# A change to a kernel

A Trainium2 kernel in Tile. Each change is traced through the code before it is run; then its result is given, and at the end why.

## The inputs

The reference program's inputs, by name, type and shape:

~~~text
x: float32 [2, 256, 256]
ctx_1024: float32 [2, 4096, 256]
mask_BxS2_bk0: bool [2, 4096]
mask_BxS2_ik0: int32 [2, 4096]
L0_xattn_Wq: float32 [256, 256]
L0_xattn_bq: float32 [256]
L0_xattn_Wk: float32 [256, 256]
L0_xattn_bk: float32 [256]
L0_xattn_Wv: float32 [256, 256]
L0_xattn_bv: float32 [256]
L0_xattn_Wo: float32 [256, 256]
L0_xattn_bo: float32 [256]
L0_attn_scale1: float32 [256]
L0_attn_scale2: float32 [256]
L0_attn_gamma: float32 [256]
L0_attn_qkv_w: float32 [768, 256]
L0_attn_proj_w: float32 [256, 256]
L0_attn_proj_b: float32 [256]
L0_attn_conv1_w: float32 [512, 256]
L0_attn_conv1_b: float32 [512]
L0_attn_conv2_w: float32 [256, 512]
L0_attn_conv2_b: float32 [256]
L0_ffn_w1_w: float32 [1024, 256]
L0_ffn_w1_s: float32 [1024]
L0_ffn_w2_w: float32 [1024, 256]
L0_ffn_w2_s: float32 [1024]
L0_ffn_h1_w: float32 [1024, 1024]
L0_ffn_h1_s: float32 [1024]
L0_ffn_h2_w: float32 [1024, 1024]
L0_ffn_h2_s: float32 [1024]
L0_ffn_w3_w: float32 [256, 1024]
L0_ffn_w3_s: float32 [256]
L1_xattn_Wq: float32 [256, 256]
L1_xattn_bq: float32 [256]
L1_xattn_Wk: float32 [256, 256]
L1_xattn_bk: float32 [256]
L1_xattn_Wv: float32 [256, 256]
L1_xattn_bv: float32 [256]
L1_attn_Wq: float32 [256, 256]
L1_attn_Wk: float32 [256, 256]
L1_attn_Wv: float32 [256, 256]
L1_attn_gamma: float32 [1]
L1_ffn_gate_w: float32 [8, 256]
L1_ffn_w_gate: float32 [8, 128, 256]
L1_ffn_w_up: float32 [8, 128, 256]
L1_ffn_w_down: float32 [8, 256, 128]
L2_xattn_Wq: float32 [256, 256]
L2_xattn_bq: float32 [256]
L2_xattn_Wk: float32 [256, 256]
L2_xattn_bk: float32 [256]
L2_xattn_Wv: float32 [256, 256]
L2_xattn_bv: float32 [256]
L2_attn_W_k: float32 [256, 256]
L2_attn_W_v: float32 [256, 256]
L2_attn_W_o: float32 [256, 256]
L2_ffn_router_w: float32 [256, 8]
L2_ffn_router_b: float32 [8]
L2_ffn_routed_w1: float32 [8, 256, 128]
L2_ffn_routed_w3: float32 [8, 256, 128]
L2_ffn_routed_w2: float32 [8, 128, 256]
L2_ffn_shared_w1: float32 [2, 256, 128]
L2_ffn_shared_w3: float32 [2, 256, 128]
L2_ffn_shared_w2: float32 [2, 128, 256]
L3_xattn_q_w: float32 [256, 256]
L3_xattn_q_b: float32 [256]
L3_xattn_k_w: float32 [256, 256]
L3_xattn_k_b: float32 [256]
L3_xattn_v_w: float32 [256, 256]
L3_xattn_v_b: float32 [256]
L3_attn_Wq: float32 [256, 256]
L3_attn_Wk: float32 [256, 256]
L3_attn_Wv: float32 [512, 256]
L3_attn_Wg: float32 [512, 256]
L3_attn_Wo: float32 [256, 512]
L3_attn_gnorm_w: float32 [128]
L3_ffn_wq: float32 [256, 256]
L3_ffn_bq: float32 [256]
L3_ffn_wk: float32 [256, 256]
L3_ffn_bk: float32 [256]
L3_ffn_wv: float32 [256, 256]
L3_ffn_bv: float32 [256]
L3_ffn_wo: float32 [256, 256]
L3_ffn_bo: float32 [256]
L3_ffn_ln1_g: float32 [256]
L3_ffn_ln1_b: float32 [256]
L3_ffn_ln2_g: float32 [256]
L3_ffn_ln2_b: float32 [256]
L3_ffn_wr: float32 [256, 8]
L3_ffn_w1: float32 [8, 256, 1024]
L3_ffn_b1: float32 [8, 1024]
L3_ffn_w2: float32 [8, 1024, 256]
L3_ffn_b2: float32 [8, 256]
~~~

## The kernel

This version passes the check below. Parts that the changes do not touch are left out, as marked.

~~~python
from contextlib import ExitStack
from functools import partial
import numpy as np
import concourse.bacc as bacc
import concourse.bass as bass
import concourse.tile as tile
from concourse import mybir
from concourse.bass_utils import run_bass_kernel_spmd
F32 = mybir.dt.float32
F32R = mybir.dt.float32r
BF16 = mybir.dt.bfloat16
U8 = mybir.dt.uint8
I32 = mybir.dt.int32
AF = mybir.ActivationFunctionType
ALU = mybir.AluOpType
AX = mybir.AxisListType
PSUM = bass.MemoryType.PSUM
DRAM = bass.MemoryType.DRAM
P = 128
B, S, D, L = 2, 256, 256, 4096
NTOK = B * S
NT = NTOK // P
QT = S // P
HEADS, HD = 16, 16
STRIP = 32
SLOT = 2048
BIG = 1.0e30
LEAST = -3.0e38
KEY_PARTS = (0, 1, 2, 0, 1, 0)
QUERY_PARTS = (0, 0, 0, 1, 1, 2)
STACK = 6 * HD
def rows128(m):
    r, n = m.shape
    return m.reshape(r // P, P, n).transpose(1, 0, 2)
def half_swapped(w):
    return np.roll(w.reshape(4, 2, 32, -1), 1, axis=1).reshape(w.shape)
def experts(w):
    return w.transpose(1, 0, 2).reshape(w.shape[1], -1)
def _slots():
    s = []
    def slot(*parts):
        s.append(parts)
    def cut(key, i):
        return lambda a: rows128(a[key].T)[:, :, i * 256 : (i + 1) * 256]
# ... lines 45 to 121 left out
SLOTS = _slots()
def _parts():
    places = {}
    for i, parts in enumerate(SLOTS):
        at = 0
        for name, r, n, _ in parts:
            places[name] = (i, at, r, n)
            at += r * n
    return places
PART_AT = _parts()
COLS = [
# ... lines 133 to 156 left out
ROWS = [
# ... lines 158 to 180 left out
    slot = np.broadcast_to(p.astype(np.float32), (P, P))
# ... lines 182 to 201 left out
def _places(sizes):
    at, places = 0, {}
    for name, n in sizes:
        places[name] = (at, n)
        at += n
    return places, at
COL_AT, NCOL = _places([(n, k) for n, k, _ in COLS])
ROW_AT, NROW = _places([(n, k) for n, k, _ in ROWS])
CONST_AT, NCONST = _places([(n, c.shape[1]) for n, c in _consts()])
def host_arrays(a):
    w = np.zeros((len(SLOTS), P, SLOT), np.float32)
    for i, parts in enumerate(SLOTS):
        at = 0
# ... lines 215 to 218 left out
    for name, k, layout in COLS:
        v = layout(a)
        cols[:, COL_AT[name][0] : COL_AT[name][0] + k] = v.reshape(k, P).T if v.ndim == 1 else v.reshape(P, k)
    ctx = a["ctx_1024"].reshape(B * L, D)
    return {
# ... lines 224 to 233 left out
def run(steps):
    for _ in steps:
        pass
class Pair:
    def __init__(self, h, l):
        self.h, self.l = h, l
    def __getitem__(self, k):
        return Pair(self.h[k], self.l[k])
    def rearrange(self, *a, **k):
        return Pair(self.h.rearrange(*a, **k), self.l.rearrange(*a, **k))
    def to_broadcast(self, shape):
        return Pair(self.h.to_broadcast(shape), self.l.to_broadcast(shape))
class Weight:
    def __init__(self, k, name):
        self.k, self.name = k, name
        self.slot, self.at, self.r, self.n = PART_AT[name]
        self.got = {}
    def __call__(self, c, lo=0, hi=None):
        a, b = c * self.n + lo, c * self.n + (self.n if hi is None else hi)
        i = a // 512
        assert (b - 1) // 512 == i
        if i not in self.got:
            self.got[i] = self.k.load_weight(self.slot, self.at + i * 512)
        return self.got[i][:, a - i * 512 : b - i * 512]
def f32(ap):
    return ap.bitcast(F32)
CLASSES = {
    "big": (4096, 12),
    "ctx": (4096, 4),
    "t4": (4096, 5),
    "pt": (4096, 2),
    "w": (4096, 11),
    "t2": (2176, 9),
    "raw": (2048, 3),
    "fill": (4096, 4),
    "fv": (2176, 3),
}
SIZE = {F32: 4, F32R: 4, BF16: 2, U8: 1, I32: 4}
class Perceiver:
    def __init__(self, ctx, tc, ins, out):
        self.tc, self.nc, self.ins, self.out = tc, tc.nc, ins, out
        self.n = 0
        pool = lambda name, **k: ctx.enter_context(tc.tile_pool(name=name, **k))
        self.pools = {c: pool(c, bufs=n) for c, (_, n) in CLASSES.items()}
        self.fix = pool("fix", bufs=1)
        self.xp = pool("x", bufs=2)
        self.rowp = pool("row", bufs=3)
        self.sm = pool("small", bufs=2)
        self.ps = {c: pool(f"ps_{c}", bufs=n, space=PSUM) for c, n in (("mm", 4), ("tp", 2), ("acc", 1), ("fill", 1))}
        self.dram = pool("dram", bufs=1, space=DRAM)
        self.flip, self.gate = 0, None
        self.wts = {}
    def t(self, pool, shape, tag, dt=F32, **k):
        self.n += 1
        return pool.tile(shape, dt, tag=tag, name=f"{tag}_{self.n}", **k)
    def tile(self, cls, shape, dt=F32):
        assert int(np.prod(shape[1:])) * SIZE[dt] <= CLASSES[cls][0], (cls, shape)
        return self.t(self.pools[cls], shape, cls, dt)
    def small(self, shape, tag, dt=F32, **k):
        return self.t(self.sm, shape, tag, dt, **k)
    def pair(self, cls, n=512):
        t = self.tile(cls, [P, 2, n], F32R)
        return Pair(t[:, 0, :], t[:, 1, :])
    def psum(self, cls="mm"):
        return self.t(self.ps[cls], [P, 512], cls)
    def psum2(self, cls="mm"):
        return self.psum(cls).rearrange("p (t d) -> p t d", t=2)
    def weight(self, name):
        if name not in self.wts:
            self.wts[name] = Weight(self, name)
        return self.wts[name]
    def load_weight(self, slot, at):
        raw = self.tile("raw", [P, 512])
        self.nc.sync.dma_start(raw, self.ins["w"][slot, :, at : at + 512])
        w = self.pair("w")
        self.split(w, raw)
        return w
    def col(self, name, i=0, n=1):
        at = COL_AT[name][0] + i
        return self.cols[:, at : at + n]
    def col_pair(self, name, i=0, n=1):
        at = COL_AT[name][0] + i
        return self.colp[:, at : at + n]
    def row(self, name, at=0, n=None):
        a, size = ROW_AT[name]
        n = n or size
        r = self.tile("t2", [P, n]) if n > 256 else self.t(self.rowp, [P, n], "row")
        load = self.nc.sync.dma_start(r, self.ins["rows"][0:1, a + at : a + at + n].to_broadcast([P, n]))
        if self.gate:
            self.after(load)
        return r
    def const(self, name, dst=None, at=0, n=None):
        a, size = CONST_AT[name]
        n = n or size
        c = self.t(self.fix, [P, n], f"c_{name}") if dst is None else dst
        load = self.nc.sync.dma_start(c, self.ins["consts"][:, a + at : a + at + n])
        if dst is not None:
            self.after(load)
        return c
    def after(self, inst, gate=None):
        gate = gate or self.gate
        self.tc.add_manual_dep(inst.ins, gate.ins.name, mybir.DependencyInfo(mybir.DependencyClass.Sync, mybir.DependencyReason.DATA), reason="not before its stage")
    def copy(self, out, in_):
        self.flip ^= 1
        if self.flip:
            self.nc.vector.tensor_copy(out, in_)
        else:
            self.nc.scalar.copy(out, in_)
    def split(self, dst, src, low=None):
        self.nc.scalar.copy(dst.h, src)
        (low or self.nc.gpsimd).tensor_tensor(dst.l, src, f32(dst.h), ALU.subtract)
    def split_v(self, dst, src):
        self.nc.vector.tensor_copy(dst.h, src)
        self.nc.gpsimd.tensor_tensor(dst.l, src, f32(dst.h), ALU.subtract)
    def split_ps(self, dst, ps, bias=None, scale=None):
        nc = self.nc
        if bias is not None:
            nc.scalar.activation(dst.h, ps, AF.Identity, bias=bias)
            nc.vector.scalar_tensor_tensor(dst.l, ps, bias, f32(dst.h), ALU.add, ALU.subtract)
        elif scale is not None:
            nc.scalar.activation(dst.h, ps, AF.Identity, scale=scale)
            nc.vector.scalar_tensor_tensor(dst.l, ps, scale, f32(dst.h), ALU.mult, ALU.subtract)
        else:
            nc.scalar.copy(dst.h, ps)
            nc.vector.tensor_tensor(dst.l, ps, f32(dst.h), ALU.subtract)
    def mm3(self, ps, a, b, start=True, stop=True, shared=False):
        mm = partial(self.nc.tensor.matmul, skip_group_check=shared)
        mm(ps, lhsT=a.h, rhs=b.h, start=start, stop=False)
        mm(ps, lhsT=a.h, rhs=b.l, start=False, stop=False)
        mm(ps, lhsT=a.l, rhs=b.h, start=False, stop=stop)
    def chain(self, ps, terms):
        for i, (a, b) in enumerate(terms):
            self.mm3(ps, a, b, i == 0, i == len(terms) - 1)
    def proj_t(self, ps, w, xT, m):
        self.chain(ps, [(w(c, m * P, (m + 1) * P), x) for c, x in enumerate(xT)])
    def proj(self, ps, xT, t, w, lo=0, hi=None):
        self.chain(ps, [(x[:, t * P : (t + 1) * P], w(c, lo, hi)) for c, x in enumerate(xT)])
    def proj_both(self, xT, w):
        ps = self.psum2()
        for t in range(QT):
            self.proj(ps[:, t, :], xT, t, w)
        return ps
    def power(self, out, in_, n):
        self.nc.gpsimd.tensor_tensor(out, in_, self.mhalf[:, :n], ALU.pow)
    def layernorm(self, x):
# ... lines 379 to 388 left out
        xn = self.tile("t2", [P, QT, D])
# ... lines 390 to 392 left out
    def transposed(self, x, n=2, cls="t4", scale=None, bias=None):
        nc = self.nc
        out = []
        for c0 in range(0, n, 2):
            ps = self.psum2()
            for c in range(2):
                for i in range(QT):
                    nc.tensor.transpose(ps[:, c, i * P : (i + 1) * P], x[i][:, (c0 + c) * P : (c0 + c + 1) * P], self.eye)
            xT = self.pair(cls).rearrange("p (c n) -> p c n", c=2)
            if scale is None:
                self.split_ps(xT, ps)
            elif bias is None:
                for c in range(2):
                    self.split_ps(xT[:, c, :], ps[:, c, :], scale=self.col(scale, c0 + c))
            else:
                u = self.tile("t2", [P, 2, S])
                for c in range(2):
                    nc.vector.tensor_scalar(u[:, c, :], ps[:, c, :], self.col(scale, c0 + c), self.col(bias, c0 + c), ALU.mult, ALU.add)
                self.split(xT, u)
            out += [xT[:, 0, :], xT[:, 1, :]]
        return out
    @staticmethod
    def tiles(x):
        return [x[:, t, :] for t in range(QT)]
    def normed_t(self, x):
        return self.transposed(self.tiles(self.layernorm(x)))
    def proj_t_all(self, w, xT, bias=None, scale=None):
        out = self.pair("t4").rearrange("p (c n) -> p c n", c=2)
        ps = self.psum2()
        for m in range(2):
            self.proj_t(ps[:, m, :], w, xT, m)
            if bias is not None:
                self.split_ps(out[:, m, :], ps[:, m, :], bias=self.col(bias, m))
        if bias is None:
            self.split_ps(out, ps, scale=scale)
        return [out[:, 0, :], out[:, 1, :]]
    @staticmethod
    def both(r):
        return r.unsqueeze(1).to_broadcast([P, 2, r.shape[1]])
    def new_x(self, b):
        return self.t(self.xp, [P, QT, D], f"x{b}")
    def add_row(self, x, row):
        xb = self.tile("t2", [P, QT, D])
        self.nc.gpsimd.tensor_tensor(xb, x, self.both(row), ALU.add)
        return xb
    def context_t(self, at):
        out = []
        for c in range(2):
            raw = self.tile("raw", [P, 512])
            self.nc.sync.dma_start(raw, self.ins["ctxT"][c * P : (c + 1) * P, at : at + 512])
            out.append(self.pair("ctx"))
            self.split(out[c], raw)
        return out
    def x_queries(self, b, pre, scale):
# ... lines 447 to 450 left out
        ps = self.psum()
        self.chain(ps[0:1, :S], [(self.col_pair(f"{pre}.bk", c), qT[c]) for c in range(2)])
        qrow = self.tile("t2", [1, S])
        nc.vector.tensor_scalar(qrow, ps[0:1, :S], scale, None, ALU.mult)
        ps = self.psum()
# ... lines 456 to 460 left out
    def x_scores(self, b, queries, masked=False):
# ... lines 462 to 465 left out
        for k in range(8):
            at = b * L + k * 512
            cT = self.context_t(at)
            if masked:
                gone = self.tile("t2", [P, 512], U8)
                nc.sync.dma_start(gone, self.ins["keep"][b : b + 1, k * 512 : (k + 1) * 512].to_broadcast([P, 512]))
                nc.vector.tensor_scalar(gone, gone, 0.0, None, ALU.is_equal)
            if k % 2 == 0:
                s.append([self.tile("big", [P, 2, 512]) for q in range(QT)])
# ... lines 475 to 498 left out
    def x_values(self, b, s):
        nc = self.nc
        acc = self.psum2("acc")
        for k in range(0, L // P, 2):
            at = b * L + k * P
            raw = self.tile("raw", [P, 2, D])
# ... lines 505 to 519 left out
        return [oT[:, 0, :], oT[:, 1, :]]
    def scaled_plus(self, b, ps, ri, xb):
        y = self.new_x(b)
        for t in range(QT):
            self.nc.vector.scalar_tensor_tensor(y[:, t, :], ps[:, t, :], ri[:, t : t + 1], xb[:, t, :], ALU.mult, ALU.add)
        self.x[b] = y
    def x_plain_out(self, b, pre, oT, ri):
        xb = self.add_row(self.x[b], self.row(f"{pre}.bv"))
        self.scaled_plus(b, self.proj_both(oT, self.weight(f"{pre}.wv")), ri, xb)
    def x0_bias(self):
        ps = self.psum()
        self.chain(ps[:, :D], [(self.col_pair("x0.bv", c).to_broadcast([P, P]), self.weight("x0.wo")(c)) for c in range(2)])
        bo = self.t(self.fix, [P, D], "x0_bo")
        self.nc.vector.tensor_add(bo, ps[:, :D], self.row("x0.bo"))
        self.bo = bo
    def x0_out(self, b, oT, ri):
        xb = self.add_row(self.x[b], self.bo)
        cT = self.proj_t_all(self.weight("x0.wv"), oT)
        self.scaled_plus(b, self.proj_both(cT, self.weight("x0.wo")), ri, xb)
    def rmsnorm_t(self, x, scale):
        nc = self.nc
        ss = self.small([P, QT], "ss")
        xr = self.tile("t2", [P, QT, D])
        for i in range(QT):
            nc.scalar.activation(xr[:, i, :], x[:, i, :], AF.Square, accum_out=ss[:, i : i + 1])
        rn = self.small([P, QT], "rn")
        self.power(rn, ss, QT)
        for i in range(QT):
            nc.vector.tensor_scalar(xr[:, i, :], x[:, i, :], rn[:, i : i + 1], 256.0**0.5 + 1e-6, ALU.mult, ALU.mult)
        return self.transposed(self.tiles(xr), scale=scale)
    def a0(self, b):
# ... lines 551 to 557 left out
        ps = self.psum2()
        for m in range(2):
            self.proj_t(ps[:, m, :], wq, xrT, m)
        sq = self.tile("t2", [P, 2, S])
        nc.scalar.activation(sq, ps, AF.Square)
        qT = self.tile("t2", [P, 2, S])
        nc.scalar.activation(qT, sq, AF.Exp, scale=-0.5)
        kx = self.tile("t2", [P, QT, D])
        v = self.tile("t2", [P, QT, 2, P])
        for i in range(QT):
            ps = self.psum()
            self.proj(ps, xrT, i, wkv)
            sq = self.tile("t2", [P, 256])
# ... lines 571 to 573 left out
        kv = self.tile("t2", [P, 2, 256])
# ... lines 575 to 584 left out
        o = self.tile("t2", [P, QT, D])
# ... lines 586 to 600 left out
        ps = self.proj_both(oT, proj)
        y = self.tile("t2", [P, QT, D])
        u = self.tile("t2", [P, QT, D])
# ... lines 604 to 608 left out
        for m in range(4):
# ... lines 610 to 613 left out
            g = self.tile("t2", [P, S])
# ... lines 615 to 617 left out
        base = self.tile("t2", [P, QT, D])
        nc.gpsimd.tensor_tensor(base, x, y, ALU.add)
        ps = self.proj_both(hT, conv2)
        u = self.tile("t2", [P, QT, D])
# ... lines 622 to 625 left out
    def f0_in(self, b, h):
        nc = self.nc
        w1, w2 = self.weight("f0.w1"), self.weight("f0.w2")
        xnT = self.normed_t(self.x[b])
        for m in range(8):
# ... lines 631 to 633 left out
            g = self.tile("t2", [P, 2, S])
# ... lines 635 to 639 left out
    def f0_mid(self, h, name, classes):
        nc = self.nc
        out = []
        for i in range(4):
# ... lines 644 to 648 left out
            for m in range(2):
                g = self.tile("t2", [P, NTOK])
# ... lines 651 to 655 left out
    def f0_out(self, b, h):
        nc = self.nc
        ps = self.proj_both([x[:, b * S : (b + 1) * S] for x in h], self.weight("f0.w3"))
        u = self.tile("t2", [P, QT, D])
        nc.vector.tensor_mul(u, ps, self.both(self.row("f0.w3")))
        y = self.new_x(b)
        nc.gpsimd.tensor_tensor(y, u, self.x[b], ALU.add)
        self.x[b] = y
    def a1(self, b):
# ... lines 665 to 672 left out
        base = self.tile("t2", [P, QT, D])
        nc.gpsimd.tensor_tensor(base, self.x[b], xn, ALU.add)
        ps = self.psum2()
# ... lines 676 to 678 left out
        nc.vector.tensor_reduce(nm, ps, axis=AX.X, op=ALU.max, negate=True)
        p = self.tile("t2", [P, QT, S])
# ... lines 681 to 686 left out
        ps = self.psum2()
        for t in range(QT):
            self.chain(ps[:, t, :], [(pT[s][:, t * P : (t + 1) * P], h[:, s, :]) for s in range(2)])
        y = self.new_x(b)
        u = self.tile("t2", [P, QT, D])
        for t in range(QT):
            nc.vector.tensor_scalar(u[:, t, :], ps[:, t, :], ri[:, t : t + 1], gamma, ALU.mult, ALU.mult)
        nc.gpsimd.tensor_tensor(y, u, base, ALU.add)
        self.x[b] = y
    def logits(self, xT, gate, bias=None):
        nc = self.nc
        ps = self.psum()
        self.chain(ps[:8, :S], [(self.col_pair(gate, 8 * c, 8), xT[c]) for c in range(2)])
        lgT = self.tile("t2", [8, S])
        nc.scalar.copy(lgT, ps[:8, :S])
        ps = self.psum()[:, : QT * 8].rearrange("p (t e) -> p t e", t=QT)
# ... lines 703 to 705 left out
        if bias is None:
            nc.vector.tensor_copy(lg, ps)
        else:
            nc.vector.tensor_add(lg, ps, bias.unsqueeze(1).to_broadcast([P, QT, 8]))
        return lg
    @staticmethod
    def wide(v):
        return v.unsqueeze(2).to_broadcast([P, v.shape[1], 8])
    def first_max(self, v, tag):
        nc, n = self.nc, v.shape[1]
        mx = self.small([P, n], f"fm_{tag}")
        nc.vector.reduce_max(mx, v, axis=AX.X)
        at = self.small([P, n, 8], "fm_at")
        nc.vector.tensor_tensor(at, v, self.wide(mx), ALU.is_equal)
        nc.vector.tensor_mul(at, at, self.first.unsqueeze(1).to_broadcast([P, n, 8]))
        most = self.small([P, n], "fm_most")
        nc.vector.reduce_max(most, at, axis=AX.X)
        hot = self.small([P, n, 8], f"fm_hot_{tag}")
        nc.vector.tensor_tensor(hot, at, self.wide(most), ALU.is_equal)
        return mx, hot
    def without(self, v, hot):
        out = self.small([P, v.shape[1], 8], "without")
        self.nc.vector.scalar_tensor_tensor(
            out.rearrange("p t e -> p (t e)"), hot.rearrange("p t e -> p (t e)"), -BIG, v.rearrange("p t e -> p (t e)"), ALU.mult, ALU.add
        )
        return out
    def f1_gates(self, b):
        nc = self.nc
        xnT = self.normed_t(self.x[b])
        top, hot = self.first_max(self.logits(xnT, "f1.gate"), "a")
        rw = self.small([P, QT], "rw")
        nc.scalar.activation(rw, top, AF.Sigmoid)
        g8 = self.small([P, QT, 8], "g8")
        nc.vector.tensor_mul(g8, hot, self.wide(rw))
        return xnT, g8
    def f1_up(self, xnT, g8):
        nc = self.nc
        wg, wu = self.weight("f1.wg"), self.weight("f1.wu")
        hs = [self.tile("big", [P, 8 * P]) for t in range(QT)]
        for q in range(2):
            for t in range(QT):
                psg, psu = self.psum(), self.psum()
                self.proj(psg, xnT, t, wg, q * 512, (q + 1) * 512)
                self.proj(psu, xnT, t, wu, q * 512, (q + 1) * 512)
                g = self.tile("t2", [P, 512])
                for j in range(4):
                    e, s = 4 * q + j, slice(j * P, (j + 1) * P)
                    ge = g8[:, t, e : e + 1]
                    nc.scalar.activation(g[:, s], psg[:, s], AF.Silu, scale=ge)
                    nc.vector.scalar_tensor_tensor(hs[t][:, e * P : (e + 1) * P], psu[:, s], ge, g[:, s], ALU.mult, ALU.mult)
        return hs
    def down(self, b, hT, weights):
        ps = self.psum2()
        for t in range(QT):
            self.chain(ps[:, t, :], [(x[:, t * P : (t + 1) * P], w) for x, w in zip(hT, weights)])
        y = self.new_x(b)
        self.nc.vector.tensor_add(y, ps, self.x[b])
        self.x[b] = y
    def f1_down(self, b, hs):
        wd = self.weight("f1.wd")
        self.down(b, self.transposed(hs, 8, "big"), [wd(e) for e in range(8)])
    def thirds(self, parts, v, tmp):
        nc = self.nc
        nc.scalar.copy(parts[0], v)
        nc.vector.tensor_tensor(tmp, v, parts[0], ALU.subtract)
        nc.vector.tensor_copy(parts[1], tmp)
        nc.vector.tensor_tensor(parts[2], tmp, parts[1], ALU.subtract)
    def parts_out(self, v, tag):
        parts = self.tile("t4", [P, 3, 2, S], BF16)
        self.thirds([parts[:, i, :, :] for i in range(3)], v, self.tile("t2", [P, 2, S]))
        dst = self.t(self.dram, [3, D, S], tag, BF16)
        self.nc.sync.dma_start(dst.rearrange("i (m p) t -> p i m t", p=P), parts)
        return dst
    def stack(self, rows, cls):
        halves = [self.tile(cls, [rows, HEADS // 2, S], BF16) for i in range(2)]
        for x in halves:
            self.after(self.nc.gpsimd.memset(x[STACK:rows, :, :], 1.0))
        return halves
    def fill(self, halves, src, order):
        for n, x in enumerate(halves):
            for i, c in enumerate(order):
                part = src[c, n * P : (n + 1) * P, :].rearrange("(h r) t -> r h t", r=HD)
                self.nc.sync.dma_start(x[i * HD : (i + 1) * HD, :, :], part)
    @staticmethod
    def head(halves):
        return lambda h: halves[h // 8][:, h % 8, :]
    def mh_queries(self, w, xT, bias, tag, cls):
        nc = self.nc
        ps = self.psum2()
        q = self.tile("t2", [P, 2, S])
        for m in range(2):
            self.proj_t(ps[:, m, :], w, xT, m)
            nc.vector.tensor_scalar(q[:, m, :], ps[:, m, :], self.col(bias, m), 0.25, ALU.add, ALU.mult)
        src = self.parts_out(q, tag)
        qs = self.stack(STACK + 4, cls)
        for x in qs:
            nc.gpsimd.memset(x[STACK : STACK + 3, :, :], 0.0)
        self.fill(qs, src, QUERY_PARTS)
        return qs
    def mh_shift(self, qs, g, keys, rows, nk, tags=("tp",)):
        nc = self.nc
        w = min(nk, 512)
        pm = self.small([P, 4, QT, nk // w], f"pm{nk}", bufs=2)
        query = self.head(qs)
        turn = 0
        for k in range(nk // w):
            for j in range(4):
                ps = None
                for t in range(QT):
                    if ps is None or w == 512:
                        ps = self.psum(tags[turn % len(tags)])
                        turn += 1
                    out = ps if w == 512 else ps[:, t * w : (t + 1) * w]
                    nc.tensor.matmul(out, lhsT=query(4 * g + j)[:rows, t * P : (t + 1) * P], rhs=keys(j, k * w, w), start=True, stop=True)
                    if w == 512:
                        nc.vector.reduce_max(pm[:, j, t, k : k + 1], ps, axis=AX.X)
                if w < 512:
                    nc.vector.reduce_max(pm[:, j, :, k], ps.rearrange("p (t n) -> p t n", t=QT), axis=AX.X)
            yield
        nm = self.small([P, 4 * QT], "mh_nm", bufs=2)
        nc.vector.tensor_reduce(nm, pm.rearrange("p j t k -> p (j t) k"), axis=AX.X, op=ALU.max, negate=True)
        parts = self.small([P, 3, 4 * QT], "mh_parts", BF16, bufs=2)
        tmp = self.small([P, 4 * QT], "mh_tmp", bufs=2)
        nc.vector.tensor_copy(parts[:, 0, :], nm)
        nc.vector.tensor_tensor(tmp, nm, parts[:, 0, :], ALU.subtract)
        nc.vector.tensor_copy(parts[:, 1, :], tmp)
        nc.vector.tensor_tensor(parts[:, 2, :], tmp, parts[:, 1, :], ALU.subtract)
        for jj in range(2):
            ps = self.psum("tp")
            for i in range(4):
                nc.tensor.matmul(ps[STACK : STACK + 3, i * P : (i + 1) * P], lhsT=parts[:, :, 4 * jj + i], rhs=self.eyeb, start=True, stop=True)
            h = 4 * g + 2 * jj
            self.copy(qs[h // 8][STACK : STACK + 3, h % 8 : h % 8 + 2, :], ps[STACK : STACK + 3, :].rearrange("p (j n) -> p j n", j=2))
    def mh_apply(self, qs, g, keys, rows, nk, v, o, cls, scale=1.0, acc="acc"):
        nc = self.nc
        acc = self.psum(acc)
        n = nk // P
        query = self.head(qs)
        for k in range(n):
            p = self.tile(cls, [P, 4, S])
# ... lines 846 to 864 left out
        ps = self.psum("tp")
# ... lines 866 to 875 left out
    def a2_merged(self):
        nc = self.nc
        wk, wv = self.weight("a2.wkT"), self.weight("a2.wv")
        u = self.tile("t2", [P, 2, P])
        for c in range(2):
            ps = self.psum()
            self.chain(ps[:, :P], [(wk(d, c * P, (c + 1) * P), wv(d, c * P, (c + 1) * P)) for d in range(2)])
            self.after(nc.vector.scalar_tensor_tensor(u[:, c, :], ps[:, :P], 0.25, self.diag, ALU.mult, ALU.mult))
        self.bd = self.pair("t4", 256).rearrange("p (c n) -> p c n", c=2)
        self.split(self.bd, u)
    def a2(self, b):
        nc = self.nc
        wk, wo = self.weight("a2.wkT"), self.weight("a2.wo")
        rows = STACK + 6
        xnT = self.normed_t(self.x[b])
        ps = self.psum2()
        for m in range(2):
            self.proj_t(ps[:, m, :], wk, xnT, m)
        q = self.tile("t2", [P, 2, S])
        nc.vector.tensor_copy(q, ps)
        sq = self.tile("t2", [P, 2, S])
        nc.scalar.activation(sq, ps, AF.Square)
        src = self.parts_out(q, f"qd2{b}")
        ps = self.psum()
        for m in range(2):
            nc.tensor.matmul(ps[:HEADS, :S], lhsT=self.half[:, m, :], rhs=sq[:, m, :], start=m == 0, stop=m == 1)
        norm = self.tile("t2", [HEADS, 2, S])
        nc.vector.tensor_copy(norm[:, 0, :], ps[:HEADS, :S])
        parts = self.tile("t2", [HEADS, 3, S], BF16)
        self.thirds([parts[:, i, :] for i in range(3)], norm[:, 0, :], norm[:, 1, :])
        nd = self.t(self.dram, [3, HEADS, S], f"nd{b}", BF16)
        nc.sync.dma_start(nd.rearrange("i h t -> h i t"), parts)
        ks, qs = self.stack(rows, "big"), self.stack(rows, "big")
        self.fill(ks, src, KEY_PARTS)
        self.fill(qs, src, QUERY_PARTS)
        for i in range(2):
            nc.sync.dma_start(ks[i][STACK : STACK + 3, :, :], nd[:, 8 * i : 8 * i + 8, :])
            nc.sync.dma_start(qs[i][STACK + 3 : rows, :, :], nd[:, 8 * i : 8 * i + 8, :])
        v = self.tile("t2", [P, QT, HEADS, HD + 1])
        self.after(nc.gpsimd.memset(v[:, :, :, HD], 1.0))
        ps = self.proj_both(xnT, wk)
        for t in range(QT):
            self.copy(v[:, t, :, :HD], ps[:, t, :].rearrange("p (h d) -> p h d", d=HD))
        o = self.tile("t2", [P, QT, D])
        key = self.head(ks)
        for g in range(4):
            keys = lambda j, at, n: key(4 * g + j)[:, at : at + n]
            run(self.mh_apply(qs, g, keys, rows, S, lambda k, j: v[:, k, 4 * g + j, :], o, "ctx", scale=0.5))
        oT = self.transposed(self.tiles(o))
        mT = self.pair("t4").rearrange("p (c n) -> p c n", c=2)
        ps = self.psum2()
        for c in range(2):
            self.mm3(ps[:, c, :], self.bd[:, c, :], oT[c])
        self.split_ps(mT, ps)
        y = self.new_x(b)
        nc.vector.tensor_add(y, self.proj_both([mT[:, 0, :], mT[:, 1, :]], wo), self.x[b])
        self.x[b] = y
    def f2_gates(self, b):
        nc = self.nc
        xnT = self.normed_t(self.x[b])
        lg = self.logits(xnT, "f2.gate", bias=self.row("f2.br"))
        v1, hot1 = self.first_max(lg, "a")
        v2, hot2 = self.first_max(self.without(lg, hot1), "b")
# ... lines 939 to 941 left out
        g1 = self.small([P, QT], "g1")
        nc.vector.tensor_scalar(g1, d, 1.0, None, ALU.add)
        nc.vector.reciprocal(g1, g1)
        g2 = self.small([P, QT], "g2")
# ... lines 946 to 948 left out
        h2 = self.small([P, QT, 8], "gh")
        nc.vector.tensor_mul(h2, hot2, self.wide(g2))
        nc.vector.tensor_add(g8, g8, h2)
        return xnT, g8
    def f2_up(self, xnT, g8):
        nc = self.nc
        w1, w3, s13 = self.weight("f2.w1"), self.weight("f2.w3"), self.weight("f2.s13")
        hs = [self.tile("big", [P, 8 * P]) for t in range(QT)]
        shared = self.tile("t2", [P, QT, 2 * P])
        for q in range(2):
            for t in range(QT):
                psg, psu = self.psum(), self.psum()
                self.proj(psg, xnT, t, w1, q * 512, (q + 1) * 512)
                self.proj(psu, xnT, t, w3, q * 512, (q + 1) * 512)
                g = self.tile("t2", [P, 512])
                nc.scalar.activation(g, psg, AF.Silu)
                for j in range(4):
                    e, s = 4 * q + j, slice(j * P, (j + 1) * P)
                    nc.vector.scalar_tensor_tensor(hs[t][:, e * P : (e + 1) * P], psu[:, s], g8[:, t, e : e + 1], g[:, s], ALU.mult, ALU.mult)
        for t in range(QT):
            ps = self.psum()
            self.proj(ps, xnT, t, s13)
            g = self.tile("t2", [P, 256])
            nc.scalar.activation(g, ps[:, :256], AF.Silu)
            nc.vector.tensor_mul(shared[:, t, :], ps[:, 256:], g)
        return hs, shared
    def f2_down(self, b, hs, shared):
        w2, s2 = self.weight("f2.w2"), self.weight("f2.s2")
        hT = self.transposed(hs, 8, "big") + self.transposed(self.tiles(shared), 2, "big")
        self.down(b, hT, [w2(e) for e in range(8)] + [s2(e) for e in range(2)])
    def kv_setup(self):
        nc = self.nc
        self.kd = [self.t(self.dram, [3, D, L], f"kd{b}", BF16) for b in range(B)]
        self.vd = [self.t(self.dram, [4, P, L // P, 4 * (HD + 1)], f"vd{b}") for b in range(B)]
        mi = self.tile("t2", [B * L // P, P], I32)
        nc.sync.dma_start(mi, self.ins["drop"].rearrange("b (k p) -> (b k) p", p=P))
        mf = self.tile("t2", [B * L // P, 4, P], BF16)
        nc.gpsimd.memset(mf, 1.0)
        nc.vector.tensor_scalar(mf[:, 3, :], mi, 0.0, -BIG, ALU.is_gt, ALU.mult)
        self.md = self.t(self.dram, [4, B, L], "md", BF16)
        nc.sync.dma_start(self.md.rearrange("r b (k p) -> (b k) r p", p=P), mf)
    def kv(self):
        nc = self.nc
        wk, wv = (self.weight(f"x3.{n}") for n in ("wk", "wv"))
        before = last = None
        for n in range(B * L // 256):
            b, at = n // (L // 256), n % (L // 256) * 256
            raw = self.tile("fv", [P, 2, 256])
            load = nc.sync.dma_start(raw, self.ins["ctxT"][:, n * 256 : (n + 1) * 256].rearrange("(c p) n -> p c n", p=P))
            if before is not None:
                self.after(load, before)
            cT = self.pair("fill").rearrange("p (c n) -> p c n", c=2)
            nc.vector.tensor_copy(cT.h, raw)
            nc.gpsimd.tensor_tensor(cT.l, raw, f32(cT.h), ALU.subtract)
            ps = self.psum2("fill")
            for m in range(2):
                self.chain(ps[:, m, :], [(wk(c, m * P, (m + 1) * P), cT[:, c, :]) for c in range(2)])
            part = self.tile("fill", [P, 2, 3, 256], BF16)
            tmp = self.tile("fv", [P, 2, 256])
            for m in range(2):
                bias = self.col("x3.bk", m)
                before = nc.scalar.activation(part[:, m, 0, :], ps[:, m, :], AF.Identity, bias=bias)
                nc.vector.scalar_tensor_tensor(tmp[:, m, :], ps[:, m, :], bias, part[:, m, 0, :], ALU.add, ALU.subtract)
            nc.vector.tensor_copy(part[:, :, 1, :], tmp)
            nc.gpsimd.tensor_tensor(part[:, :, 2, :], tmp, part[:, :, 1, :], ALU.subtract)
            for m in range(2):
                nc.sync.dma_start(self.kd[b].rearrange("i d n -> d i n")[m * P : (m + 1) * P, :, at : at + 256], part[:, m, :, :])
            ps = self.psum2("fill")
            for k in range(2):
                self.chain(ps[:, k, :], [(cT[:, c, k * P : (k + 1) * P], wv(c)) for c in range(2)])
            v = self.tile("fv", [P, 4, 2, 4, HD + 1])
            ones = nc.gpsimd.memset(v[:, :, :, :, HD], 1.0)
            if last is not None:
                self.after(ones, last)
            for k in range(2):
                last = nc.scalar.copy(v[:, :, k, :, :HD], ps[:, k, :].rearrange("p (g j d) -> p g j d", g=4, d=HD))
            nc.sync.dma_start(
                self.vd[b][:, :, at // P : at // P + 2, :].rearrange("g p k e -> p g k e"),
                v.rearrange("p g k j d -> p g k (j d)"),
            )
    def x3_keys(self, b, g, gate=None):
        nc = self.nc
        n = L // 4
        ks = [[self.tile("big", [STACK + 4, 2, n], BF16) for jj in range(2)] for i in range(4)]
        for i in range(4):
            cols = slice(i * n, (i + 1) * n)
            for jj in range(2):
                h, k = 4 * g + 2 * jj, ks[i][jj]
                for r, c in enumerate(KEY_PARTS):
                    part = self.kd[b][c, h * HD : (h + 2) * HD, cols].rearrange("(h r) n -> r h n", r=HD)
                    load = nc.sync.dma_start(k[r * HD : (r + 1) * HD, :, :], part)
                    if gate is not None:
                        self.after(load, gate)
                more = self.md[:, b, cols].unsqueeze(1).to_broadcast([4, 2, n])
                load = nc.sync.dma_start(k[STACK:, :, :], more)
                if gate is not None:
                    self.after(load, gate)
        return lambda j, at, w: ks[at // n][j // 2][:, j % 2, at % n : at % n + w]
    def x3_values(self, b, g, gate):
        vs = []
        for i in range(4):
            vs.append(self.tile("t2", [P, 8, 4, HD + 1]))
            self.after(self.nc.sync.dma_start(vs[i].rearrange("p k j d -> p k (j d)"), self.vd[b][g, :, 8 * i : 8 * i + 8, :]), gate)
        return lambda k, j: vs[k // 8][:, k % 8, j, :]
    def x3(self, then):
        nc = self.nc
        rows = STACK + 4
        bv = self.row("x3.bv")
        steps = [(b, g) for b in range(B) for g in range(4)]
        qs, xb, o, keys, vals = {}, {}, {}, {}, {}
        def ready(i):
            b, g = steps[i]
            if g == 0:
                xnT = self.normed_t(self.x[b])
                xb[b] = self.add_row(self.x[b], bv)
                qs[b] = self.mh_queries(self.weight("x3.wq"), xnT, "x3.bq", f"qd3{b}", "t4")
                o[b] = self.tile("t2", [P, QT, D])
            gate = self.gate if i == 0 else self.mark if i > 1 else None
            keys[i] = self.x3_keys(b, g, self.gate if i == 0 else None)
            vals[i] = self.x3_values(b, g, self.gate if i == 0 else self.mark)
            return self.mh_shift(qs[b], g, keys[i], rows, L)
        run(ready(0))
        for i, (b, g) in enumerate(steps):
            apply = self.mh_apply(qs[b], g, keys.pop(i), rows, L, vals.pop(i), o[b], "ctx")
            next(apply)
            shift = ready(i + 1) if i + 1 < len(steps) else iter(())
            for k, _ in enumerate(apply):
                if k % 4 == 1:
                    next(shift, None)
            run(shift)
            if g == 3:
                y = self.new_x(b)
                nc.gpsimd.tensor_tensor(y, o[b], xb[b], ALU.add)
                self.x[b] = y
                then(b)
    def a3(self, b):
        nc = self.nc
        ws = {f"a3.{n}": Weight(self, f"a3.{n}") for n in ("wq", "wqs", "wk", "wks", "wv", "wg", "wo")}
        gn = self.row("a3.gn")
        gw = gn.unsqueeze(1).to_broadcast([P, 4, P])
        xnT = self.normed_t(self.x[b])
        turn = self.const("turn", self.tile("t2", [P, 2 * S])).rearrange("p (i n) -> p i n", i=2)
        qT = self.tile("t2", [P, 2, S])
        kT = self.tile("t4", [P, 2, 2, S])
        self.after(nc.gpsimd.memset(kT[64:, 0, :, :], 0.0))
        self.after(nc.gpsimd.memset(kT[:64, 1, :, :], 0.0))
        for i, n in enumerate("qk"):
# ... lines 1096 to 1099 left out
            u, w = self.tile("t2", [P, 2, S]), self.tile("t2", [P, 2, S])
            nc.vector.tensor_mul(u, ps[0], self.both(turn[:, 0, :]))
            nc.vector.tensor_mul(w, ps[1], self.both(turn[:, 1, :]))
            if i == 0:
                nc.gpsimd.tensor_tensor(qT, u, w, ALU.add)
            else:
                nc.gpsimd.tensor_tensor(kT[:64, 0, :, :], u[:64], w[:64], ALU.add)
                nc.vector.tensor_tensor(kT[64:, 1, :, :], u[64:], w[64:], ALU.add)
        v, gg = self.tile("fill", [P, QT, 512]), self.tile("fill", [P, QT, 512])
        for i in range(QT):
            ps = self.psum()
            self.proj(ps, xnT, i, ws["a3.wv"])
            nc.vector.tensor_copy(v[:, i, :], ps)
            ps = self.psum()
            self.proj(ps, xnT, i, ws["a3.wg"])
            nc.scalar.activation(gg[:, i, :], ps, AF.Silu)
            g4 = gg[:, i, :].rearrange("p (h n) -> p h n", h=4)
            nc.gpsimd.tensor_tensor(g4, g4, gw, ALU.mult)
        on = self.tile("fill", [P, QT, 512])
        aT = []
        for h in range(4):
            decay = self.const("decay", self.tile("t2", [P, 512]), 512 * h, 512).rearrange("p (t n) -> p t n", t=2)
# ... lines 1122 to 1125 left out
            aT.append(self.tile("t2", [P, 2, S]))
            nc.vector.tensor_mul(aT[h], ps, decay)
        for t in range(QT):
# ... lines 1129 to 1132 left out
            sq = self.tile("t2", [P, 4, P])
            nc.scalar.activation(sq, ps, AF.Square)
            ss = self.small([P, 4], "ss3")
            nc.vector.reduce_sum(ss, sq, axis=AX.X)
            nc.vector.tensor_scalar(ss, ss, 1.0 / P, 1e-5, ALU.mult, ALU.add)
            rs = self.small([P, 4], "rs3")
            self.power(rs, ss, 4)
            u = self.tile("t2", [P, 4, P])
            nc.vector.tensor_mul(u, ps, rs.unsqueeze(2).to_broadcast([P, 4, P]))
            nc.gpsimd.tensor_tensor(on[:, t, :], u.rearrange("p h n -> p (h n)"), gg[:, t, :], ALU.mult)
        onT = self.transposed(self.tiles(on), 4)
        y = self.new_x(b)
        nc.vector.tensor_add(y, self.proj_both(onT, ws["a3.wo"]), self.x[b])
        self.x[b] = y
    def f3_attn(self, b):
        nc = self.nc
        rows = STACK + 3
        wk, wv, wo = (Weight(self, f"f3.{n}") for n in ("wk", "wv", "wo"))
        xn = self.layernorm(self.x[b])
        hT = self.transposed(self.tiles(self.layernorm(xn)), scale="f3.g1", bias="f3.c1")
        qs = self.mh_queries(Weight(self, "f3.wq"), hT, "f3.bq", f"qdf{b}", "fill")
        kk = self.tile("t2", [P, 2, S])
        ps = self.psum2()
# ... lines 1156 to 1161 left out
        bv = self.row("f3.bv").rearrange("p (h d) -> p h d", d=HD)
        v = self.tile("t2", [P, QT, HEADS, HD + 1])
        self.after(nc.gpsimd.memset(v[:, :, :, HD], 1.0))
        ps = self.proj_both(hT, wv)
        for t in range(QT):
            nc.vector.tensor_add(v[:, t, :, :HD], ps[:, t, :].rearrange("p (h d) -> p h d", d=HD), bv)
        o = self.tile("t2", [P, QT, D])
# ... lines 1169 to 1175 left out
        xb = self.add_row(xn, self.row("f3.bo"))
        oT = self.transposed(self.tiles(o))
        y = self.tile("t2", [P, QT, D])
# ... lines 1179 to 1185 left out
    def moe(self, h2s, base):
# ... lines 1187 to 1207 left out
        ps = self.psum()
# ... lines 1209 to 1231 left out
        gate, gk = sm("r_gate"), sm("r_gk")
# ... lines 1233 to 1239 left out
        self.gate = nc.vector.tensor_scalar(place, place, -1.0, None, ALU.add)
# ... lines 1241 to 1247 left out
        for i in range(NT):
            pm.append(self.tile("ctx", [P, 8, cap], F32R))
            gm = self.tile("t4", [P, 8, cap])
# ... lines 1251 to 1270 left out
        for e in range(8):
# ... lines 1272 to 1274 left out
            for half in range(2):
# ... lines 1276 to 1278 left out
                h = self.tile("t2", [P, 512])
# ... lines 1280 to 1289 left out
            u = self.tile("t2", [P, D])
# ... lines 1291 to 1297 left out
        for b in range(B):
# ... lines 1299 to 1302 left out
            o = self.tile("t2", [P, QT, D])
# ... lines 1304 to 1334 left out
    def x_layer(self, pre, scale, masked, out, then, between=None):
        q = [self.x_queries(b, pre, scale) for b in range(B)]
        s = [self.x_scores(b, q[b], masked) for b in range(B)]
        p = []
        for b in range(B):
            e, ri = self.x_exp(s[b])
            oT = self.x_values(b, e)
            out(b, oT, ri)
            if b == 0:
                then(0)
    def run(self):
        self.setup()
        self.kv_setup()
        self.x_layer("x0", 1.0 / 16.0, True, self.x0_out_first, self.a0)
        self.a0(1)
        h = []
        for b in range(B):
            self.f0_in(b, h)
        h = self.f0_mid(h, "h1", ("big", "ctx"))
        h = self.f0_mid(h, "h2", ("big", "big"))
        for b in range(B):
            self.f0_out(b, h)
        self.x_layer("x1", 1.0, False, lambda b, o, r: self.x_plain_out(b, "x1", o, r), self.a1)
        self.a1(1)
        g = [self.f1_gates(b) for b in range(B)]
        hs = [self.f1_up(*g[b]) for b in range(B)]
        for b in range(B):
            self.f1_down(b, hs[b])
        self.x_layer("x2", 4.0, False, lambda b, o, r: self.x_plain_out(b, "x2", o, r), lambda b: (self.a2_merged(), self.a2(b)))
        self.a2(1)
        g = [self.f2_gates(b) for b in range(B)]
        hs = [self.f2_up(*g[b]) for b in range(B)]
        for b in range(B):
            self.f2_down(b, *hs[b])
        self.kv()
        f = []
        def then(b):
            self.a3(b)
            f.append(self.f3_attn(b))
        self.x3(then)
        self.moe([x for x, _ in f], [x for _, x in f])
    def x0_out_first(self, b, oT, ri):
        if b == 0:
            self.x0_bias()
        self.x0_out(b, oT, ri)
def kernel(**inputs):
    arrays = host_arrays({k: np.asarray(v) for k, v in inputs.items()})
    nc = bacc.Bacc("TRN2", target_bir_lowering=False, num_devices=1)
    ins = {n: nc.dram_tensor(f"in_{n}", a.shape, mybir.dt.from_np(a.dtype), kind="ExternalInput").ap() for n, a in arrays.items()}
    out = nc.dram_tensor("out", (NTOK, D), F32, kind="ExternalOutput").ap()
    with tile.TileContext(nc, schedule_with_timeline_sim=True) as tc, ExitStack() as ctx:
        Perceiver(ctx, tc, ins, out).run()
    r = run_bass_kernel_spmd(nc, [{f"in_{n}": a for n, a in arrays.items()}], core_ids=[0])
    return r.results[0]["out"].reshape(B, S, D)
~~~

## The check

Each version is built for the chip and then run in the instruction-level simulator with its race detector on. The run must end, and the outputs must be finite and agree with the reference within bounds. A version can fail by a data race, a semaphore race, a deadlock, NaN or inf, wrong values, a read of memory that it has not written, or a refusal by the build. The simulator fills memory that was never written with NaN and refuses most reads of bytes that still belong to an earlier tile. Tile gives a tile its slot at its first write; tiles of one tag take their slots in the order in which the code first writes them, while other ready work may be reordered; a deadlock over slots is found when the kernel is built. The race detector takes semaphore waits and drains, with what follows from them, as order. Queue order serves between TensorE's matmuls and transposes, except in the row-tile case below; on another engine it does not order a compute instruction's write after an earlier compute instruction's read, whatever the distance. It also counts as data races, when nothing orders them, two engines on one PSUM bank and 32-partition quadrant, reads included; two matmuls from different row tiles of one tiling mode into one bank and quadrant; and two Pool instructions in which different Q7 cores both read or both write the same 16 partitions, the cores being counted from each operand's start partition. A wait on an engine's compute instruction covers its earlier compute instructions. Most reads of SBUF or PSUM bytes last written under another tensor's name are refused, padding included.

## Change 1, to the kernel above

~~~diff
--- before.py
+++ after.py
@@ -244,8 +244,8 @@
     def to_broadcast(self, shape):
         return Pair(self.h.to_broadcast(shape), self.l.to_broadcast(shape))
 class Weight:
-    def __init__(self, k, name):
-        self.k, self.name = k, name
+    def __init__(self, k, name, cls="w"):
+        self.k, self.cls = k, cls
         self.slot, self.at, self.r, self.n = PART_AT[name]
         self.got = {}
     def __call__(self, c, lo=0, hi=None):
@@ -253,7 +253,7 @@
         i = a // 512
         assert (b - 1) // 512 == i
         if i not in self.got:
-            self.got[i] = self.k.load_weight(self.slot, self.at + i * 512)
+            self.got[i] = self.k.load_weight(self.slot, self.at + i * 512, self.cls)
         return self.got[i][:, a - i * 512 : b - i * 512]
 def f32(ap):
     return ap.bitcast(F32)
@@ -262,11 +262,11 @@
     "ctx": (4096, 4),
     "t4": (4096, 5),
     "pt": (4096, 2),
-    "w": (4096, 11),
-    "t2": (2176, 9),
+    "w": (4096, 9),
+    "t2": (2176, 8),
     "raw": (2048, 3),
-    "fill": (4096, 4),
-    "fv": (2176, 3),
+    "fill": (4096, 6),
+    "fv": (2176, 4),
 }
 SIZE = {F32: 4, F32R: 4, BF16: 2, U8: 1, I32: 4}
 class Perceiver:
@@ -279,7 +279,7 @@
         self.xp = pool("x", bufs=2)
         self.rowp = pool("row", bufs=3)
         self.sm = pool("small", bufs=2)
-        self.ps = {c: pool(f"ps_{c}", bufs=n, space=PSUM) for c, n in (("mm", 4), ("tp", 2), ("acc", 1), ("fill", 1))}
+        self.ps = {c: pool(f"ps_{c}", bufs=n, space=PSUM) for c, n in (("mm", 3), ("tp", 3), ("acc", 1), ("fill", 1))}
         self.dram = pool("dram", bufs=1, space=DRAM)
         self.flip, self.gate = 0, None
         self.wts = {}
@@ -302,10 +302,10 @@
         if name not in self.wts:
             self.wts[name] = Weight(self, name)
         return self.wts[name]
-    def load_weight(self, slot, at):
+    def load_weight(self, slot, at, cls):
         raw = self.tile("raw", [P, 512])
         self.nc.sync.dma_start(raw, self.ins["w"][slot, :, at : at + 512])
-        w = self.pair("w")
+        w = self.pair(cls)
         self.split(w, raw)
         return w
     def col(self, name, i=0, n=1):
@@ -978,6 +978,9 @@
         self.down(b, hT, [w2(e) for e in range(8)] + [s2(e) for e in range(2)])
     def kv_setup(self):
         nc = self.nc
+        self.kv_w = [Weight(self, f"x3.{n}", "fill") for n in ("wk", "wv")]
+        for w in self.kv_w:
+            w(0)
         self.kd = [self.t(self.dram, [3, D, L], f"kd{b}", BF16) for b in range(B)]
         self.vd = [self.t(self.dram, [4, P, L // P, 4 * (HD + 1)], f"vd{b}") for b in range(B)]
         mi = self.tile("t2", [B * L // P, P], I32)
@@ -989,7 +992,7 @@
         nc.sync.dma_start(self.md.rearrange("r b (k p) -> (b k) r p", p=P), mf)
     def kv(self):
         nc = self.nc
-        wk, wv = (self.weight(f"x3.{n}") for n in ("wk", "wv"))
+        wk, wv = self.kv_w
         before = last = None
         for n in range(B * L // 256):
             b, at = n // (L // 256), n % (L // 256) * 256
@@ -1047,7 +1050,7 @@
     def x3_values(self, b, g, gate):
         vs = []
         for i in range(4):
-            vs.append(self.tile("t2", [P, 8, 4, HD + 1]))
+            vs.append(self.tile("fv", [P, 8, 4, HD + 1]))
             self.after(self.nc.sync.dma_start(vs[i].rearrange("p k j d -> p k (j d)"), self.vd[b][g, :, 8 * i : 8 * i + 8, :]), gate)
         return lambda k, j: vs[k // 8][:, k % 8, j, :]
     def x3(self, then):
@@ -1055,15 +1058,13 @@
         rows = STACK + 4
         bv = self.row("x3.bv")
         steps = [(b, g) for b in range(B) for g in range(4)]
-        qs, xb, o, keys, vals = {}, {}, {}, {}, {}
+        qs, o, keys, vals = {}, {}, {}, {}
         def ready(i):
             b, g = steps[i]
             if g == 0:
                 xnT = self.normed_t(self.x[b])
-                xb[b] = self.add_row(self.x[b], bv)
                 qs[b] = self.mh_queries(self.weight("x3.wq"), xnT, "x3.bq", f"qd3{b}", "t4")
-                o[b] = self.tile("t2", [P, QT, D])
-            gate = self.gate if i == 0 else self.mark if i > 1 else None
+                o[b] = self.new_x(b)
             keys[i] = self.x3_keys(b, g, self.gate if i == 0 else None)
             vals[i] = self.x3_values(b, g, self.gate if i == 0 else self.mark)
             return self.mh_shift(qs[b], g, keys[i], rows, L)
@@ -1077,9 +1078,9 @@
                     next(shift, None)
             run(shift)
             if g == 3:
-                y = self.new_x(b)
-                nc.gpsimd.tensor_tensor(y, o[b], xb[b], ALU.add)
-                self.x[b] = y
+                nc.gpsimd.tensor_tensor(o[b], o[b], self.both(bv), ALU.add)
+                nc.vector.tensor_add(o[b], o[b], self.x[b])
+                self.x[b] = o[b]
                 then(b)
     def a3(self, b):
         nc = self.nc
~~~

### Trace

1. The hunks, in order.
- `Weight.__init__` gains `cls`, default "w"; `self.name` is dropped.
- `Weight.__call__` passes `self.cls` to `load_weight`.
- `CLASSES`: "w" 11→9, "t2" 9→8, "fill" 4→6, "fv" 3→4 slots.
- PSUM pools: "mm" 4→3, "tp" 2→3.
- `load_weight` takes its pair from pool `cls`.
- `kv_setup` builds x3.wk and x3.wv in "fill" and loads chunk 0 of each.
- `kv` uses `self.kv_w`.
- `x3_values` takes its four tiles from "fv" instead of "t2".
- `x3`: `xb` and the unused `gate` go; `o[b]` becomes `self.new_x(b)`, tag `x{b}`, pool `xp` with bufs=2.
- At g == 3, two in-place adds on `o[b]`, on GpSimd and then VectorE.

2. Space. PSUM: 3+3+1+1 = 8 banks, as 4+2+1+1 was. SBUF per partition: w −8192, fill +8192, t2 −2176, fv +2176, net 0. A `vs` tile is 8·4·17·4 = 2176 bytes, equal to the "fv" limit, so the assert holds. No printed line reads `Weight.name`.

3. "fill". The old code had no weight there and four slots. `w(0)` gives a = 0, i = 0, one pair of 4096 bytes per weight. `wk(c, m*P, (m+1)*P)` for two chunks c of a 256-wide output spans 512 columns, one chunk i = 0. Two slots are held until the end of `kv`, leaving 6−2 = 4 for `cT` and `part`. Each trip needs one of each, and both die within the trip. After `kv`, `a3` holds `v`, `gg`, `on` (3) and `f3_attn` two query halves and two key halves; six slots hold them. `split` writes both halves of the pair before `kv` reads them.

4. "fv" inside `kv`: `raw`, `tmp`, `v` per trip, three live at most, four slots. Inside `x3`: step i takes four tiles, all slots. `ready(i+1)` is traced after `next(apply)`, so the loads of `vals[i+1]` need the slots of `vals[i]`. `vs[0]` is last read at k = 7, `vs[3]` at k = 31 of apply i. Does apply i need anything that waits on those loads? `mh_shift` reads `qs` and `keys` only, not `vals`. The readers of `vals[i+1]` are in apply i+1, and no "fv" tile is created in apply's printed lines (`cls` is "ctx"). The first loads read `vd[0]` and follow the last `kv` tile in tag order, and `kv` needs nothing of `x3`. No cycle appears among the printed lines; the rest of `mh_apply` and the setting of `self.mark` are left out.

5. Tag `x{b}`, two slots. Step 0: `self.x[0]` from `down` holds one slot. `o[0]` gets the other at its first write in `mh_apply`; the earlier x0 tile was last read by `tensor_add(y, ps, self.x[b])` in `down`, so it is free. Step 3: `tensor_add(o[b], o[b], self.x[b])` is the last read of the old tile. `a3(0)` then writes `y = self.new_x(b)` into that slot while reading `o[0]`: two live. For b = 1, `ready(4)` runs during step 3, and `o[1]` is first written in step 4 beside `self.x[1]`: two live again. The tag closes.

6. Values of `o[b]`. Four groups g write four heads of 16 columns each, 256 columns, the same writes the old `tensor_tensor(y, o[b], xb[b])` relied on but now under the new tile's name, before the add reads it. The sum (o + bv) + x replaces o + (x + bv), a rounding change in fp32. The GpSimd add has SBUF operands only, all from partition 0, with output exactly over the first input. The VectorE add reads what GpSimd wrote, a read after write on one tile that Tile guards with a semaphore.

7. `bv` now lives until step 7. It is 256 wide, so `n > 256` is false and it sits in `rowp`, tag "row", three slots. `then(0)` runs at step 3: `gn` (in "row" if at most 256 wide, used as `[P, 4, P]`, so 128), `f3.bv`, `f3.bo`, and any rows in left-out lines. Two slots remain. `gn` is last read in the `gg` loop of `a3`, `f3.bv` in the `v` adds, which precede `self.row("f3.bo")`. Neither reader depends on the next row, so two slots cycle.

8. "mm" with three banks. `f1_up`, `f2_up`: `psg, psu` take two. Trip (q0,t0) takes slots A, B; (q0,t1) takes C for `psg`, then needs A, freed after Silu of trip 0, which depends only on trip 0. `a3` holds two (`ps[0]`, `ps[1]`). In `a2` the first `ps` is read by copy and Square before the next. No printed place holds four; the left-out bodies are not assessed.

9. "t2" with eight slots. In `x3`, the change removes `xb`, `o` (two batches overlapping) and up to eight `vs` tiles from the tag, so pressure falls there. `a2`: q, sq, norm, parts, the tmp of `parts_out`, v, o; xn dies in `transposed`. At most seven. `a3`: turn, qT, u, w, then four `aT` plus `decay` plus qT = 6, then aT×4, sq, u = 6. `f2_up`: `shared[0]` lives across `f2_up(1)`, with `shared[1]` and g: three or four. `a0`: qT, kx, v, kv, o, with short-lived sq, about six or seven; parts left out.

10. "w" with nine slots. Weights from `self.weight` are cached and live from batch 0's use to batch 1's. `f2_up(0)` reads w1, w3, s13 and `f2_up(1)` reads them again. Each of w1 and w3 has n = 1024 and c = 0, 1, so 2048 columns, four pairs. For q = 0: a = 0 and 1024, i = 0, 2; for q = 1: i = 1, 3. That is eight pairs. `self.proj(ps, xnT, t, s13)` fills a 512-wide bank (`ps[:, :256]`, `ps[:, 256:]`), so n = 512: c = 0 gives i = 0, c = 1 gives i = 1, two pairs. Total ten against nine slots; the old eleven held them.

11. Can the tenth pair wait for a slot? The second s13 pair needs one of nine tiles released. All eight w1/w3 tiles have readers in `f2_up(1)`, and the first s13 pair too. The earliest release comes after batch 1's q = 0 matmuls. Those write "mm" tiles that the code writes after batch 0's s13 `ps`, and tiles of one tag are first written in code order. That order binds first writes only: the s13 `ps` of t = 0 is first written by the c = 0 term, which has its pair. The `ps` of t = 1 likewise starts with c = 0. Both then stay open awaiting the tenth pair, holding two of three banks. Batch 1's `psg` takes the third. Its Silu needs `g` in "t2", after the s13 `g` tiles in tag order, whose first write is Silu of the unfinished `ps`. So `psg` is never released, `psu` gets no bank, and w1 pair 0 still has readers at t = 1. Besides, batch 1 loads nothing that could help. The cycle closes: tenth pair → batch 1 matmuls → "mm" bank → `g` order → s13 `ps` → tenth pair.

12. Weighing. Space, `x3` and the "fill", "fv", "row" and x tags close. The ten live pairs of `f2_up` in nine "w" slots form a cycle that holds on every schedule under the tag-order rule; `f1_up` needs only eight. An earlier shortage in `a0` or `f0` would be of the same kind. The forecast is a slot deadlock found at build.

Verdict before the run: it deadlocks (chance of passing: 10 in 100).

### Result

The version deadlocked.

~~~text
DeadlockException: Deadlock detected!
Tile w_1656_8012 (needed by I-8013, InstTensorCopy from kernel.py::343) is waiting for a slot of tag 'w' of pool 'w' (bufs=9); all of that tag's slots are held by w_1627_7888, w_1629_7893, w_1631_7904, w_1633_7909, w_1641_7948, w_1643_7953, w_1645_7964, w_1647_7969, w_1654_8007.
Tile raw_1693_8187 (needed by I-8188, InstDMACopy from kernel.py::307) is waiting for a slot of tag 'raw' of pool 'raw' (bufs=3); all of that tag's slots are held by raw_1655_8010, raw_1689_8177, raw_1691_8182.
Tile mm_1664_8038 (needed by I-8045, InstMatmult from kernel.py::361) is waiting for a slot of tag 'mm' of pool 'ps_mm' (bufs=3); all of that tag's slots are held by mm_1652_8004, mm_1658_8024, mm_1663_8037.
If the tiles on a line above must be live at the same time, raise bufs= for their tag or give some of them another tag.
  line 1386, in kernel: with tile.TileContext(nc, schedule_with_timeline_sim=True) as tc, ExitStack() as ctx:
~~~

## Trying a fix

Steps 10 and 11 found this fault: w_1656 is their tenth pair, the second s13 chunk, and nine "w" slots are held by w_1627 to w_1654. mm_1664 is batch 1's psu, behind mm_1652, mm_1658 and mm_1663. One spare "fill" slot of 4096 bytes supplies the tenth.

~~~diff
--- before.py
+++ after.py
@@ -263,8 +263,8 @@
     "t4": (4096, 5),
     "pt": (4096, 2),
-    "w": (4096, 9),
+    "w": (4096, 10),
     "t2": (2176, 8),
     "raw": (2048, 3),
-    "fill": (4096, 6),
+    "fill": (4096, 5),
     "fv": (2176, 4),
 }
~~~

Ten slots hold the eight w1 and w3 pairs and both s13 pairs, so every s13 bank completes and batch 1 proceeds. Space is unchanged, as both classes have 4096 bytes. "fill" keeps three slots beside the kv weights, enough for one cT and one part, and five for a3 and f3_attn, which passed with four. The risk is a later shortage: "t2" with eight or "w" with ten in the left-out lines of f3_attn and moe. Chance of passing: 77 in 100.

The patched version passed the check.

The run confirms that ten "w" and five "fill" slots pass the check; the patched version was not run on a chip. It cures the fault, since the tenth pair has a slot of its own. It gives up one of the change's two extra "fill" slots, so `kv` keeps three beside its weights. Both edits ran together, so no run shows that "fill" had to shrink. It is not the only mend that the printed lines suggest: `Weight` now takes a class, so the two s13 pairs could be taken from "fill", which has four slots beside the kv weights and whose `kv` tiles come later in tag order. That was not run.

## Why change 1 failed

The deciding rule is slot count against tiles live together: a slot returns after its tile's last reader, and `self.weight` puts that reader in batch 1. The rule comes from Tile's slot handling, the code and the message. Before the change eleven "w" slots held all ten pairs with one to spare, so the bank and `g` order could not close this cycle.

On a chip. The build stops while the instructions are being ordered, so no program exists and nothing reaches a chip.

The trace in hindsight. Steps 10 and 11 decided it, and both hold.

Step 10 took n = 1024 and n = 512 from the slices, since `_slots` is left out; the build's report agrees with both.

Steps 4, 7, 8 and 9 rested partly on left-out bodies (`mh_apply`, `f3_attn`, parts of `a0`). The patched version keeps the change's sizes for "mm", "tp", "t2" and "fv", and its pass settles those doubts for the check only. Step 3 counted six "fill" slots, and the patched version passed with five. Step 12's possible earlier shortage in `a0` or `f0` was not reported, and no second fault showed.

To carry over. When a change lowers a pool's `bufs`, count the tiles of that tag that must be live together, following any cache such as `self.weight` that stretches a tile's life over both batches. Then check whether the readers that would free a slot sit behind the tile that waits.
